# A change to a kernel

A Trainium2 kernel in raw Bass. Each change is traced through the code before it is run; then its result is given, and at the end why.

## The inputs

From the reference program:

~~~python
kernel_name = 'mk_lm_tower_d1_tok_ids4096_r4_4f096e'
~~~

The reference program's inputs, by name, type and shape:

~~~text
x: int32 [8, 512]
L0_tok_probs: float32 [8]
L0_tok_E_in: float32 [8, 50257, 32]
L0_tok_W_out: float32 [8, 1024, 32]
L0_attn_in_proj_w: float32 [1024, 4096]
L0_attn_conv_w: float32 [2048, 4]
L0_attn_conv_b: float32 [2048]
L0_attn_x_proj_w: float32 [96, 2048]
L0_attn_dt_proj_w: float32 [2048, 64]
L0_attn_dt_bias: float32 [2048]
L0_attn_A_log: float32 [2048, 16]
L0_attn_D_param: float32 [2048]
L0_attn_out_proj_w: float32 [1024, 2048]
L0_attn_dt_ln_w: float32 [64]
L0_attn_B_ln_w: float32 [16]
L0_attn_C_ln_w: float32 [16]
L0_ffn_W: float32 [1024, 1024]
L0_ffn_b: float32 [1024]
L0_ffn_A: float32 [64, 1024]
L0_ffn_B: float32 [1024, 64]
L0_ffn_gate_w: float32 [4, 1024]
L0_ffn_gate_b: float32 [4]
~~~

## The kernel

This version passes the check below. Parts that the changes do not touch are left out, as marked.

~~~python
from contextlib import ExitStack
import concourse.bass as bass
from concourse import mybir
ALU = mybir.AluOpType
ACT = mybir.ActivationFunctionType
AX = mybir.AxisListType
F32 = mybir.dt.float32
I32 = mybir.dt.int32
P = 128
TB = 4
GT = 4
HB = 2
# ... lines 13 to 18 left out
STEPS = 64
SLOTS = 4 * STEPS
# ... lines 21 to 39 left out
FOLD_SLOT = {at + m: (c, m) for c, at in FOLD_AT.items() for m in range(16)}
# ... lines 41 to 52 left out
A_TAP = {4 * (27 + c) + 1: c for c in range(16)}
A_SILU = {4 * (29 + 2 * q) + 2: q for q in range(8)}
A_SP = {slot + 5: gi for slot, gi in D_SLOT.items()}
V_S = {4 * h + (49 if tp else 42, 81)[half]: (tp, half) for tp, h in HALVES for half in range(2)}
V_M = {4 * (h + 20) + 3: tp for tp, h in HALVES}
V_SC = {4 * (h + 23) + 3: tp for tp, h in HALVES}
V_CH = {4 * (h + 24) + 3: tp for tp, h in HALVES}
V_ADD = {4 * h + (109, 126)[half]: (tp, half) for tp, h in HALVES for half in range(2)}
V_CONV = A_TAP
V_SUM = {slot + 7: gi for slot, gi in D_SLOT.items()}
V_E2, V_NORM, A_NORM, V_SCALE = 24, 4 * 45 + 2, 4 * 46, 4 * 47 + 2
P_E2, P_NORM = V_E2 + 5, A_NORM + 4
P_RS = {slot + 4: tp for slot, tp in A_RS.items()}
def dt_in_x(gn, g, i):
# ... lines 67 to 80 stand in the diff
    eng.wait_ge(sem, value)
class It:
    def __init__(self, b, nb):
        self.b = b
        self.nb = nb
        self.scan = 0 <= b < nb
        self.behind = 1 <= b <= nb
        self.ahead = b < nb - 1
        self.scan_before = 1 <= b <= nb
        self.ahead2 = b + 2 < nb
    def z_tiles(self):
        own = {slot: (self.b, tile) for slot, tile in Z_SLOT.items() if tile >= 4} if self.scan else {}
        if self.b == 0:
            own = {slot: (b, tile) for slot, (b, tile) in own.items() if tile >= 12}
# ... lines 95 to 98 left out
    def fills(self):
        b, rows = self.b, []
        if self.ahead:
            rows += [(slot, bank, (kind, b + 1)) for kind, slot in (("E1", E1_SLOT), ("E3", E3_SLOT)) for bank in "mx"]
            rows += [(E2_SLOT[2 * k], bank, ("E2", b + 1)) for k, bank in enumerate("mx")]
# ... lines 104 to 109 left out
        rows += [(slot, "mx"[dt_in_x(4 * b + g + 1, g, i)], ("D", 4 * b + g + 1, i)) for slot, (g, i) in D_SLOT.items()
# ... lines 111 to 117 left out
def orders(nb):
    rows = [("mx", (kind, 0)) for kind in ("E1", "E2", "E3")]
    rows += [("x", ("XP", 0)), ("m", ("B", 0))]
    rows += [("mx"[dt_in_x(0, 3, i)], ("D", 0, i)) for i in range(GT)]
    place = {("X", 0, c): c for c in range(16)}
    for b in range(nb + 1):
        rows += [(bank, key) for slot, bank, key in It(b, nb).fills()]
# ... lines 125 to 128 left out
    for banks, key in rows:
        for bank in banks:
            emptied[bank][key] = count[bank]
            if last[bank] is not None and last[bank][0] == "D":
                dt_before[bank][key] = GT * last[bank][1] + last[bank][2] + 1
            last[bank] = key
            if key[0] != "D":
                count[bank] += 1
# ... lines 137 to 140 left out
def build(nc, ids, ein, wout, probs_col, w_in, conv_w, conv_b, wx, dtw, dt_bias, a_log, d_par, ln_w,
          w_o, w_f, ag, bt, gate_b, out):
    NB, L, H = out.shape
# ... lines 144 to 146 left out
    N = a_log.shape[2]
# ... lines 148 to 153 left out
    GROUPS = DT // GT
    assert GROUPS * N == STEPS and L == TB * P
    m_dram = nc.dram_tensor("m_in", (2 * DT, P, 2 * P), F32, kind="Internal").ap()
    low_dram = nc.dram_tensor("low_spill", (NB, P, 2 * L), F32, kind="Internal").ap()
    xc_dram = nc.dram_tensor("xc_spill", (NB, DT, P, L), F32, kind="Internal").ap()
    sz_dram = nc.dram_tensor("silu_z_spill", (NB, DT, P, L), F32, kind="Internal").ap()
    y_dram = nc.dram_tensor("y_spill", (NB, DT, P, L), F32, kind="Internal").ap()
    b_dram = nc.dram_tensor("b_rows", (NB, 1, N * L), F32, kind="Internal").ap()
    bias_dram = nc.dram_tensor("dt_bias_row", (1, DT * P), F32, kind="Internal").ap()
    m_fill, x_fill, m_after_dt, x_after_dt, ring = orders(NB)
    by_place = {place: key for key, place in ring.items()}
    with ExitStack() as ctx:
        def sb(name, shape, dt=F32):
            return ctx.enter_context(nc.sbuf_tensor(name, shape, dt))
        def psum(name, shape):
            return ctx.enter_context(nc.psum_tensor(name, shape, F32))
        def sem(name):
            return ctx.enter_context(nc.semaphore(name))
# ... lines 172 to 174 left out
        low = sb("low", [P, TB, RANK])
        lowT = sb("lowT", [P, 2, TB, 2, P])
        lowTb = sb("lowTb", [P, HB, 2, P])
        idx = sb("idx", [P, TB], I32)
        wout_sb = sb("wout_sb", [P, 2, H])
        g_sb = sb("g_sb", [P, 2, RANK])
        wx_sb = sb("wx_sb", [P, DT, E])
        dtw_sb = sb("dtw_sb", [R + 1, L])
        ag_sb = sb("ag_sb", [P, KH, LC])
        bt_sb = sb("bt_sb", [LR + 2, H])
        res = sb("res", [P, HB, H])
        h2nT = sb("h2nT", [P, KH, LH])
        xmT = sb("xmT", [LR + 2, LH])
# ... lines 188 to 194 stand in the diff
        h_sb = sb("h_sb", [P, NH, L])
        b_row = sb("b_row", [P, 4, L])
        y_acc = sb("y_acc", [P, TB, GT * P])
        y_part = sb("y_part", [P, 2, GT * P])
        dtB = sb("dtB", [R + 1 + N, L])
        cz = sb("cz", [P, 2, 2, L])
        z_st = sb("z_st", [P, 2, 2, L])
        xm = sb("xm", [P, HB, LR + 2])
        bcn = sb("bcn", [P, TB, E + 1])
        bc_sq = sb("bc_sq", [P, TB, E + 1])
        c_now = sb("c_now", [P, TB, N])
# ... lines 206 to 212 stand in the diff
        d_sb = sb("d_sb", [P, DT])
        lnw_sb = sb("lnw_sb", [P, E + 1])
        eps_sb = sb("eps_sb", [P, 2])
        gb_sb = sb("gb_sb", [P, TB, NR])
        pc_sb = sb("pc_sb", [P, 2])
        var1 = sb("var1", [P, TB])
        rstd1 = sb("rstd1", [P, TB])
        stats2 = sb("stats2", [P, HB, 2, 6])
        mv2 = sb("mv2", [P, HB, 2])
        rstd2 = sb("rstd2", [P, HB])
        lnv2 = sb("lnv2", [P, HB])
        rms = sb("rms", [P, 3, TB])
        rms_sum = sb("rms_sum", [P, 3, TB])
        root1 = sb("root1", [P, 2, TB])
        root2 = sb("root2", [P, 2, HB])
        root3 = sb("root3", [P, 2, 3, TB])
        route = sb("route", [P, 3, HB, NR])
        route1 = sb("route1", [P, 4, HB])
        chunks = [h_sb[:, 0:8, :].rearrange("p i t -> p (i t)").rearrange("p (e d) -> p e d", e=4),
                  dt_sb[:, :, :, :].rearrange("p a i t -> p (a i t)").rearrange("p (e d) -> p e d", e=4),
# ... lines 233 to 238 left out
        hT_ps = psum("hT_ps", [P, 2, L])
        f_ps = psum("f_ps", [P, HB, L])
        m_ps = psum("m_ps", [P, L])
        x_ps = psum("x_ps", [P, L])
        x_bank = (dA_ps[:, 0, :], dA_ps[:, 1, :], hT_ps[:, 0, :], hT_ps[:, 1, :])
        w_loaded = [sem(f"w_loaded{j}") for j in range(4)]
        y_loaded = [sem(f"y_loaded{j}") for j in range(4)]
        m_loaded = [sem(f"m_loaded{j}") for j in range(4)]
        m_stored = [sem(f"m_stored{j}") for j in range(4)]
        chunk_loaded = [sem(f"chunk_loaded{j}") for j in range(3)]
        y_stored = [sem(f"y_stored{j}") for j in range(2)]
        b_loaded = [sem(f"b_loaded{j}") for j in range(4)]
        u_loaded = [sem(f"u_loaded{j}") for j in range(2)]
        first_stored = [sem(f"first_stored{j}") for j in range(4)]
        cz_stored = [sem(f"cz_stored{j}") for j in range(2)]
        z_stored = [sem(f"z_stored{j}") for j in range(2)]
        low_loaded = [sem(f"low_loaded{j}") for j in range(TB)]
        xcg_loaded, szg_loaded, dtw_loaded, idx_loaded, lowb_loaded, wf_loaded, bt_loaded = (
            sem(n) for n in ("xcg_loaded", "szg_loaded", "dtw_loaded", "idx_loaded", "lowb_loaded", "wf_loaded", "bt_loaded"))
        low_stored, out_stored, b_stored, bias_stored, consts, consts_w = (
            sem(n) for n in ("low_stored", "out_stored", "b_stored", "bias_stored", "consts", "consts_w"))
        hT_ready, back_mm, dt_mm, o_step, emb_mm, f_step, l3_mm, fl_mm, rt_mm, f_mm, e1_mm, e2_mm, e3_mm, x_mm, z_mm, xp_mm, bct_mm = (
            sem(n) for n in ("hT_ready", "back_mm", "dt_mm", "o_step", "emb_mm", "f_step", "l3_mm", "fl_mm", "rt_mm", "f_mm",
                             "e1_mm", "e2_mm", "e3_mm", "x_mm", "z_mm", "xp_mm", "bct_mm"))
# ... lines 263 to 270 stand in the diff
                             "rrms_near", "newton"))
        dev_done = sem("dev_done")
        e_chain, l_chain, conv_chain, sh_chain, rt_chain, bc_chain = (
            sem(n) for n in ("e_chain", "l_chain", "conv_chain", "sh_chain", "rt_chain", "bc_chain"))
        setup_v, setup_a, setup_p, wp_chain, wpc_ready, g_ready = (
            sem(n) for n in ("setup_v", "setup_a", "setup_p", "wp_chain", "wpc_ready", "g_ready"))
        exp_done, low_scaled, tap_done, silu_done, zsilu_done, sp_chain, sp_done, exp_scores, sums_copied, wt_evac, st_evac = (
            sem(n) for n in ("exp_done", "low_scaled", "tap_done", "silu_done", "zsilu_done", "sp_chain", "sp_done",
                             "exp_scores", "sums_copied", "wt_evac", "st_evac"))
        mul_done, dtu_done, yg_done = (sem(n) for n in ("mul_done", "dtu_done", "yg_done"))
        NCONST = 11
        before_first = It(-1, NB)
        block = ctx.enter_context(nc.Block())
        def pair_at(ba, q):
            return z_st[:, q % 2, :, :] if ba == 0 and q % 4 >= 2 else cz[:, q % 2, :, :]
        def run(step):
            for b in range(NB + 1):
                for s in range(STEPS):
                    step(It(b, NB), s)
        @block.sync
        def _(sp):
            def load_w(bb, pos, src):
# ... lines 293 to 295 left out
                elif prev % 24 < 16:
# ... lines 297 to 322 left out
            def load_dtw(gn):
                ge(sp, dt_mm, 4 * gn)
                gi = gn % GROUPS
                sp.dma_start(dtw_sb[0:R, :], dtw[:, gi * L:(gi + 1) * L]).then_inc(dtw_loaded, 16)
                sp.dma_start(dtw_sb[R:R + 1, :], bias_dram[:, gi * L:(gi + 1) * L]).then_inc(dtw_loaded, 16)
            def load_u(gn, gi, bn):
                ge(sp, mul_done, 64 * (gn - 1))
# ... lines 330 to 341 left out
            def load_idx(bn):
                for tb in range(TB):
                    ge(sp, low_loaded[tb], 16 * bn)
                sp.dma_start(idx[:, :], ids[bn]).then_inc(idx_loaded, 16)
            def step(it, s):
                bb = it.b - 1
                z_tiles = it.z_tiles()
                for slot in range(4 * s, 4 * s + 4):
                    if it.behind and slot in O_SLOT and O_SLOT[slot][3] == 0:
# ... lines 351 to 354 left out
                        elif half == 0:
# ... lines 356 to 422 left out
        def _(pool):
            nc.gpsimd.memset(zero_sb, 0.0).then_inc(setup_p, 1)
            pool.wait_ge(setup_p, 1)
            nc.gpsimd.affine_select(out=ident[:, :], in_=zero_sb, compare_op=ALU.not_equal, fill=1.0, base=0,
# ... lines 427 to 441 left out
            def delta(gn, i):
                p = gn % 2
                pool.wait_ge(dt_done, 4 * gn + i + 1)
                if i == 0:
                    pool.wait_ge(u_loaded[p], 8 * (gn - p) + 16)
                nc.gpsimd.tensor_tensor(u_sb[:, p, i, :], u_sb[:, p, i, :], dt_sb[:, p, i, :], ALU.mult) \
                    .then_inc(dtu_done, 1)
            def add_part(S):
                tb = TB - 1
                if S < 0 or S % 16 in (0, 15):
                    return
                pool.wait_ge(part_scaled, scaled_count(S) + 1)
                if S % 16 > 1:
                    pool.wait_ge(part_added, pool_count(S - 1) + 1)
                nc.gpsimd.tensor_tensor(y_acc[:, tb, :], y_acc[:, tb, :], y_part[:, S % 2, :], ALU.add).then_inc(part_added, 1)
            def add_parts(S):
                if (S - 3) % 16 != 14:
# ... lines 459 to 464 stand in the diff
                    steps_taken[0] += 1
                    ins.then_inc(newton, 1)
                    pool.wait_ge(newton, steps_taken[0])
                then(nc.gpsimd.tensor_tensor(tmp, v, y, ALU.mult))
                then(nc.gpsimd.tensor_tensor(tmp, tmp, y, ALU.mult))
                then(nc.gpsimd.tensor_scalar(tmp, tmp, -0.5, 1.5, ALU.mult, ALU.add))
                return nc.gpsimd.tensor_tensor(y, y, tmp, ALU.mult)
            def plus(out, v, times, eps):
                steps_taken[0] += 1
                nc.gpsimd.tensor_scalar(out, v, times, eps, ALU.mult, ALU.add).then_inc(newton, 1)
            def first_root(ba):
                pool.wait_ge(rstd1_near, 2 * ba + 2)
                plus(root1[:, 0, :], var1[:, :], 1.0, EPS_LN)
                pool.wait_ge(newton, steps_taken[0])
                closer(rstd1[:, :], root1[:, 0, :], root1[:, 1, :]).then_inc(rstd1_done, 1)
            def second_root(bb, tp):
                at = 2 * bb + tp
                pool.wait_ge(rstd2_near, at + 1)
# ... lines 483 to 485 left out
                pool.wait_ge(rstd2_done, at + 1)
                ge(pool, rt_mm, at)
                nc.gpsimd.tensor_tensor(xm[:, :, LR], root2[:, 0, :], rstd2[:, :], ALU.mult).then_inc(dev_done, 1)
            def project_root(ba):
                pool.wait_ge(rrms_near, ba + 1)
                plus(root3[:, 0, 0, :], rms_sum[:, 0, :], 1.0 / R, EPS_RMS)
                plus(root3[:, 0, 1:3, :], rms_sum[:, 1:3, :], 1.0 / N, EPS_RMS)
                pool.wait_ge(newton, steps_taken[0])
                closer(rms[:, :, :], root3[:, 0, :, :], root3[:, 1, :, :]).then_inc(rrms_done, 1)
            def step(it, s):
                S, g, n = STEPS * it.b + s, s // 16, s % 16
                G = GROUPS * it.b + g
                if it.behind and not it.scan and s < 2:
                    add_parts(S)
                if it.scan:
                    pool.wait_ge(b_loaded[s % 4], 16 * (16 * it.b + s // 4 + 1))
                    for i in range(GT):
# ... lines 503 to 508 stand in the diff
                            .then_inc(mul_done, 1)
                for slot in range(4 * s, 4 * s + 4):
                    if it.behind and slot in P_RS:
                        second_root(it.b - 1, P_RS[slot])
                    if it.ahead and slot == P_E2:
                        first_root(it.b + 1)
                    if it.ahead and slot == P_NORM:
                        project_root(it.b + 1)
                if n in (2, 4) and (it.scan if g else it.scan_before):
                    for k in range(2):
                        i = n - 2 + k
                        pool.wait_ge(gate_done, 4 * (G - 1) + i + 1)
                        if k == 0:
                            pool.wait_ge(szg_loaded, 16 * (2 * (G - 1) + n // 2))
# ... lines 523 to 526 left out
                if it.ahead2 and GATHER_AT <= s < GATHER_AT + 2 * TB and (s - GATHER_AT) % 2 == 0:
                    gather(it.b + 2, (s - GATHER_AT) // 2)
            for tb in range(TB):
                gather(0, tb)
            first_root(0)
            for tb in range(TB):
                gather(1, tb)
            project_root(0)
            for i in range(GT):
# ... lines 536 to 538 left out
        def _(pe):
            def weights_turned():
                pe.wait_ge(setup_p, 8)
                pe.wait_ge(wpc_ready, 2)
                banks = (f_ps[:, 0, :], f_ps[:, 1, :], m_ps[:, :], x_ps[:, :])
                for q, bank in enumerate(banks):
                    for hk in (2 * q, 2 * q + 1):
                        for k in range(2):
                            mm = nc.tensor.transpose(bank[:, ((hk % 2) * 2 + k) * P:((hk % 2) * 2 + k + 1) * P],
                                                     wpc[:, k, hk * P:(hk + 1) * P], ident[:, :])
                    mm.then_inc(wt_mm, 1)
            def gram():
                pe.wait_ge(wt_evac, 4)
                for k in range(2):
                    for hk in range(KH):
                        mm = nc.tensor.matmul(m_ps[:, k * RANK:(k + 1) * RANK], wpcT[:, hk, k * P:(k + 1) * P], wpcT[:, hk, :],
                                              start=(hk == 0), stop=(hk == KH - 1))
                mm.then_inc(g_mm, 1)
            def m_empty(key):
                if key in m_after_dt:
                    pe.wait_ge(dt_done, m_after_dt[key])
                else:
                    ge(pe, m_free, m_fill[key])
            def x_empty(key):
                if key in x_after_dt:
                    pe.wait_ge(dt_done, x_after_dt[key])
# ... lines 565 to 578 left out
                    mm = nc.tensor.matmul(f_ps[:, 0, 0:LC], ones_sb[:, :], ag_sb[:, k, :], start=(k == 0), stop=(k == KH - 1))
                mm.then_inc(ag_mm, 1)
            def fold_rows(c, k, hk):
                if hk == 0:
                    if k == 0:
                        pe.wait_ge(chunk_loaded[chunk_at[c]], 16 * (chunk_at[:c].count(chunk_at[c]) + 1))
                    ge(pe, st_evac, 2 * (c - 1) + k + 1)
                mm = nc.tensor.matmul(f_ps[:, k, :].rearrange("p (e d) -> p e d", e=4), wpcT[:, hk, k * P:(k + 1) * P],
                                      chunks[chunk_at[c]][:, :, hk * P:(hk + 1) * P], start=(hk == 0), stop=(hk == KH - 1))
                if hk == KH - 1:
                    mm.then_inc(chunk_mm, 1)
            def states_transposed(it, s, tb):
                S, G = STEPS * it.b + s, GROUPS * it.b + s // 16
                if tb == 0:
# ... lines 593 to 600 stand in the diff
                    pe.wait_ge(stt_done, stt_count(S, tb - 2) + 1)
                for i in range(GT):
                    mm = nc.tensor.transpose(hT_ps[:, tb % 2, i * P:(i + 1) * P],
                                             h_sb[:, (4 * S + i) % NH, tb * P:(tb + 1) * P], ident[:, :])
                mm.then_inc(hT_ready, 1)
            def y_back(it, s, half):
                G = GROUPS * it.b + s // 16
                for i in (2 * half, 2 * half + 1):
                    if i == 0:
                        pe.wait_ge(stt_done, stt_count(STEPS * it.b + s, 0))
                    elif i >= 2:
                        pe.wait_ge(gate_done, 4 * (G - 1) + i - 1)
                    for tb in range(TB):
                        mm = nc.tensor.transpose(hT_ps[:, i % 2, tb * P:(tb + 1) * P], y_acc[:, tb, i * P:(i + 1) * P],
                                                 ident[:, :])
                    mm.then_inc(back_mm, 1)
            def dt_raw(gn, g, i):
                if i == 0:
                    pe.wait_ge(dtw_loaded, 32 * (gn + 1))
                if dt_in_x(gn, g, i):
                    x_empty(("D", gn, i))
                else:
                    m_empty(("D", gn, i))
                bank = x_ps if dt_in_x(gn, g, i) else m_ps
                nc.tensor.matmul(bank[:, :], dtw_sb[:, i * P:(i + 1) * P], dtB[0:R + 1, :], start=True, stop=True) \
# ... lines 626 to 658 left out
            def rank_scores(bb, tp, m):
# ... lines 660 to 665 left out
                for k in range(2 * (m % 4), 2 * (m % 4) + 2):
                    mm = nc.tensor.matmul(x_ps[:, tb * LC:(tb + 1) * LC], h2nT[:, k, tb * P:(tb + 1) * P],
# ... lines 668 to 682 left out
            def mask_turned(bb, tp):
                pe.wait_ge(routed, 2 * bb + tp + 1)
                pe.wait_ge(dev_done, 2 * bb + tp + 1)
                m_empty(("T", bb, tp))
                for tb in range(HB):
                    mm = nc.tensor.transpose(m_ps[0:LR + 2, tb * P:(tb + 1) * P], xm[:, tb, :], ident[:, :])
# ... lines 689 to 698 left out
            def low_turned(ba, kind, ready):
                m_empty((kind, ba))
                x_empty((kind, ba))
                for tb in range(TB):
                    bank = m_ps if tb < 2 else x_ps
                    for k in range(2):
                        mm = nc.tensor.transpose(bank[:, ((tb % 2) * 2 + k) * P:((tb % 2) * 2 + k + 1) * P],
                                                 low[:, tb, k * P:(k + 1) * P], ident[:, :])
                mm.then_inc(ready, 1)
            def low_plain(ba):
                for tb in range(TB):
# ... lines 710 to 714 left out
            def low_gram(ba, tb):
# ... lines 716 to 718 left out
                bank = m_ps if tb < 2 else x_ps
                for k in range(2):
                    mm = nc.tensor.matmul(bank[:, (tb % 2) * RANK:(tb % 2 + 1) * RANK], lowT[:, ba % 2, tb, k, :], g_sb[:, k, :],
                                          start=(k == 0), stop=(k == 1))
                if tb == TB - 1:
                    mm.then_inc(e2_mm, 1)
            def in_rows(kind, batch, tile, bank, done):
# ... lines 726 to 728 left out
                for k in range(2):
                    mm = nc.tensor.matmul(bank, m_ring[:, j, k * P:(k + 1) * P], lowT[:, batch % 2, :, k, :],
                                          start=(k == 0), stop=(k == 1))
                mm.then_inc(done, 1)
            def x_rows(ba, c):
                m_empty(("X", ba, c))
                in_rows("X", ba, c, m_ps[:, :], x_mm)
            def z_rows(bz, tile):
                if z_in_x(tile):
                    x_empty(("Z", bz, tile))
                    in_rows("Z", bz, tile, x_ps[:, :], z_mm)
                else:
                    m_empty(("Z", bz, tile))
                    in_rows("Z", bz, tile, m_ps[:, :], z_mm)
            def xp_rows(ba, q, tb):
# ... lines 744 to 747 left out
                for c in (2 * q, 2 * q + 1):
                    mm = nc.tensor.matmul(x_ps[:, tb * E:(tb + 1) * E], pair_at(ba, q)[:, c % 2, tb * P:(tb + 1) * P],
                                          wx_sb[:, c, :], start=(c == 0 and tb == 0), stop=(c == 15),
                                          skip_group_check=True)
                if tb == TB - 1:
                    mm.then_inc(xp_mm, 1)
            def bc_turned(ba):
                pe.wait_ge(bc_done, ba + 1)
                m_empty(("B", ba))
                for k in range(TB):
                    mm = nc.tensor.transpose(m_ps[0:R + 1 + N, k * P:(k + 1) * P], bcn[:, k, 0:R + 1 + N], ident[:, :])
# ... lines 759 to 801 left out
            def fill_at(it, at):
                if at + LAG < SLOTS:
                    fill(it, at + LAG)
                elif it.b < NB:
                    fill(It(it.b + 1, NB), at + LAG - SLOTS)
            def step(it, s):
# ... lines 808 to 813 left out
                for tb in range(TB):
# ... lines 815 to 825 left out
            def xp_pair(q):
                for tb in range(TB):
# ... lines 828 to 835 left out
            for tb in range(TB):
# ... lines 837 to 842 left out
            nc.tensor.transpose(hT_ps[0:DT, 1, 0:P], dtb_sb[:, :], ident[:, :]).then_inc(bias_mm, 1)
# ... lines 844 to 864 left out
            for i in range(GT):
                dt_raw(0, 3, i)
            run(step)
        @block.vector
        def _(dve):
            def linked(chain, at, ins):
                ins.then_inc(chain, 1)
                dve.wait_ge(chain, at)
            def accumulate(S, tb):
                n = S % 16
                dve.wait_ge(hT_ready, 4 * S + tb + 1)
                if n == 0:
                    nc.vector.tensor_scalar(y_acc[:, tb, :], hT_ps[:, tb % 2, :], c_now[:, tb, n:n + 1], None, ALU.mult) \
                        .then_inc(stt_done, 1)
# ... lines 879 to 884 stand in the diff
                                                   scalar=c_now[:, tb, n:n + 1], in1=y_acc[:, tb, :],
                                                   op0=ALU.mult, op1=ALU.add).then_inc(stt_done, 1)
            def gate(it, s, i):
                G = GROUPS * it.b + s // 16 - 1
                gp = (s // 16 - 1) % GROUPS
                dve.wait_ge(back_mm, 4 * G + i + 1)
                if i == 0:
                    dve.wait_ge(xcg_loaded, 16 * (G + 1))
                nc.vector.scalar_tensor_tensor(out=xcg[:, i, :], in0=xcg[:, i, :], scalar=d_sb[:, 4 * gp + i:4 * gp + i + 1],
                                               in1=hT_ps[:, i % 2, :], op0=ALU.mult, op1=ALU.add).then_inc(gate_done, 1)
# ... lines 895 to 901 stand in the diff
                for k, bank in enumerate((m_ps, x_ps)):
                    v = bank[:, :].rearrange("p (b r) -> p b r", b=2)
                    nc.vector.tensor_tensor(v, v, low[:, 2 * k:2 * k + 2, :], ALU.mult).then_inc(e_chain, 1)
                dve.wait_ge(e_chain, 2 * ba + 2)
                ge(dve, rstd1_done, ba)
                for k, (bank, done) in enumerate(((m_ps, m_free), (x_ps, x_free))):
                    nc.vector.tensor_reduce(var1[:, 2 * k:2 * k + 2], bank[:, :].rearrange("p (b r) -> p b r", b=2), AX.X, ALU.add) \
                        .then_inc(done, 1)
            def second_stats(bb, tp, half):
                dve.wait_ge(f_free, f_fill(bb, tp, F_O + half) + 1)
                for tb in range(HB):
                    nc.vector.bn_stats(stats2[:, tb, half, :], res[:, tb, half * L:(half + 1) * L]).then_inc(l_chain, 1)
            def second_moments(bb, tp):
                dve.wait_ge(l_chain, 4 * (2 * bb + tp) + 2 * HB)
# ... lines 916 to 920 left out
            def add_rows(bb, tp, half):
                dve.wait_ge(f_mm, 4 * bb + 2 * tp + half + 1)
                for tb in range(HB):
                    ins = nc.vector.scalar_tensor_tensor(out=res[:, tb, half * L:(half + 1) * L], in0=f_ps[:, tb, :],
                                                         scalar=rstd2[:, tb:tb + 1], in1=res[:, tb, half * L:(half + 1) * L],
                                                         op0=ALU.mult, op1=ALU.add)
                ins.then_inc(f_free, 1)
            def conv(ba, c, bank, done):
                base = 2 * (16 * ba + c)
                row = pair_at(ba, c // 2)[:, c % 2, :]
                dve.wait_ge(tap_done, 16 * ba + c + 1)
                for j in (1, 2):
                    linked(conv_chain, base + j, nc.vector.scalar_tensor_tensor(
                        out=row[:, j:L], in0=bank[:, 0:L - j], scalar=cw_sb[:, c, 3 - j:4 - j], in1=row[:, j:L],
                        op0=ALU.mult, op1=ALU.add))
                nc.vector.scalar_tensor_tensor(out=row[:, 3:L], in0=bank[:, 0:L - 3], scalar=cw_sb[:, c, 0:1], in1=row[:, 3:L],
                                               op0=ALU.mult, op1=ALU.add).then_inc(done, 1)
            def scores(bb, tp):
                base = 3 * (2 * bb + tp)
                dve.wait_ge(x_free, x_fill["FL", bb, tp] + 1)
                dve.wait_ge(rstd2_done, 2 * bb + tp + 1)
                linked(sh_chain, base + 1, nc.vector.tensor_tensor(route[:, 0, :, :], fl_sb[:, :, LR:LC],
                                                                   rstd2[:, :].unsqueeze(2).to_broadcast([P, HB, NR]), ALU.mult))
                linked(sh_chain, base + 2, nc.vector.tensor_tensor(route[:, 0, :, :], route[:, 0, :, :], gb_sb[:, 0:HB, :],
                                                                   ALU.add))
                linked(sh_chain, base + 3, nc.vector.tensor_reduce(route1[:, 0, :], route[:, 0, :, :], AX.X, ALU.max))
                nc.vector.tensor_tensor(route[:, 0, :, :], route[:, 0, :, :],
                                        route1[:, 0, :].unsqueeze(2).to_broadcast([P, HB, NR]), ALU.subtract) \
                    .then_inc(shifted, 1)
            def choose(bb, tp):
                base = 10 * (2 * bb + tp)
                ex, pr, mk = route[:, 1, :, :], route[:, 0, :, :], route[:, 2, :, :]
                total, top, inv = route1[:, 1, :], route1[:, 2, :], route1[:, 3, :]
                at = [base]
                def then(ins):
                    at[0] += 1
                    linked(rt_chain, at[0], ins)
                dve.wait_ge(exp_scores, 2 * bb + tp + 1)
                then(nc.vector.tensor_reduce(total, ex, AX.X, ALU.add))
# ... lines 960 to 973 left out
                ins.then_inc(routed, 1)
            cuts = ((0, R), (R + 1, R + 1 + N), (R + 1 + N, E + 1))
            def project_squares(ba):
                x = x_ps[:, 0:TB * E].rearrange("p (b c) -> p b c", b=TB)
                dve.wait_ge(xp_mm, 8 * ba + 8)
                ge(dve, c_copied, ba)
# ... lines 980 to 984 left out
                for k, (lo, hi) in enumerate(cuts):
                    ins = nc.vector.tensor_reduce(rms_sum[:, k, :], bc_sq[:, :, lo:hi], AX.X, ALU.add)
                ins.then_inc(rms_done, 1)
            def project_scale(ba):
                dve.wait_ge(rrms_done, ba + 1)
                for k, (lo, hi) in enumerate(cuts):
                    ins = nc.vector.tensor_tensor(bc_sq[:, :, lo:hi], bcn[:, :, lo:hi],
                                                  rms[:, k, :].unsqueeze(2).to_broadcast([P, TB, hi - lo]), ALU.mult)
                linked(bc_chain, 3 * ba + 3, ins)
                nc.vector.tensor_tensor(bcn[:, :, :], bc_sq[:, :, :], lnw_sb[:, :].unsqueeze(1).to_broadcast([P, TB, E + 1]), ALU.mult) \
                    .then_inc(bc_done, 1)
            def beside(it, slot):
# ... lines 997 to 1008 left out
                if it.ahead:
# ... lines 1010 to 1015 left out
                    if slot in V_CONV:
                        conv(ba, V_CONV[slot], m_ps, m_free)
# ... lines 1018 to 1021 left out
                if it.b == 0 and slot == AG_SLOT + 7:
                    dve.wait_ge(ag_mm, 1)
                    nc.vector.scalar_tensor_tensor(out=ag_sb[:, :, :], in0=f_ps[:, 0, 0:LC].unsqueeze(1).to_broadcast([P, KH, LC]),
                                                   scalar=-1.0 / H, in1=ag_sb[:, :, :], op0=ALU.mult, op1=ALU.add).then_inc(ag_done, 1)
            def step(it, s):
                S, n = STEPS * it.b + s, s % 16
                last = it.scan if s else it.scan_before
                earlier = it.scan if s > 1 else it.scan_before
                for i in range(GT):
                    if it.scan:
                        dve.wait_ge(exp_done, 4 * S + i + 1)
                        dve.wait_ge(mul_done, 4 * S + i + 1)
                        if i < 2:
                            ge(dve, hT_ready, 4 * (S - 2 + i))
                        nc.vector.tensor_tensor_scan(h_sb[:, (4 * S + i) % NH, :], dA_ps[:, i % 2, :], dBx[:, (4 * S + i) % NX, :], 0.0,
                                                     ALU.mult, ALU.add).then_inc(scan_done, 1)
                    if i < LAG and earlier and by_vector(S - 2, LAG + i):
                        accumulate(S - 2, LAG + i)
                    if i >= LAG and last and n != 1 and by_vector(S - 1, i - LAG):
# ... lines 1041 to 1045 left out
                if s == 1 and it.scan:
                    dve.wait_ge(bc_done, it.b + 1)
                    nc.vector.tensor_copy(c_now[:, :, :], bcn[:, :, R + 1 + N:E + 1]).then_inc(c_copied, 1)
                    dve.wait_ge(c_copied, it.b + 1)
# ... lines 1050 to 1056 left out
            linked(wp_chain, 3, nc.vector.tensor_reduce(var1[:, 0:2], wout_sb[:, :, :], AX.X, ALU.add))
            linked(wp_chain, 4, nc.vector.tensor_scalar(var1[:, 0:2], var1[:, 0:2], -1.0 / H, None, ALU.mult))
            for k in range(2):
                nc.vector.tensor_scalar(wpc[:, k, :], wout_sb[:, k, :], var1[:, k:k + 1], None, ALU.add).then_inc(wpc_ready, 1)
# ... lines 1061 to 1068 left out
            for i in range(GT):
# ... lines 1070 to 1072 left out
        def _(act):
            def weights_turned():
                banks = (f_ps[:, 0, :], f_ps[:, 1, :], m_ps[:, :], x_ps[:, :])
                for q, bank in enumerate(banks):
                    act.wait_ge(wt_mm, q + 1)
                    nc.scalar.activation(wpcT[:, 2 * q:2 * q + 2, :], bank.rearrange("p (h j) -> p h j", h=2), ACT.Copy) \
                        .then_inc(wt_evac, 1)
                act.wait_ge(g_mm, 1)
                nc.scalar.activation(g_sb[:, :, :], m_ps[:, :].rearrange("p (k r) -> p k r", k=2), ACT.Copy, scale=1.0 / H) \
                    .then_inc(g_ready, 1)
            def fold_stored(c, k):
                at = 2 * c + k
                j = at % 4
                act.wait_ge(chunk_mm, at + 1)
                ge(act, m_stored[j], 16 * (at // 4))
                nc.scalar.activation(folded[:, j, :], f_ps[:, k, :], ACT.Copy).then_inc(st_evac, 1)
                act.wait_ge(st_evac, at + 1)
# ... lines 1090 to 1099 stand in the diff
                    nc.scalar.activation(tmp, tmp, ACT.Exp, scale=-1.0).then_inc(sp_chain, 1)
                else:
                    act.wait_ge(sp_chain, base + 2)
                    nc.scalar.activation(tmp, tmp, ACT.Ln, bias=1.0).then_inc(sp_done, 1)
            def softplus_parts(gn, g, i):
                for part in range(3):
                    softplus_part(gn, g, i, part)
            def sums_kept(half):
                act.wait_ge(sums_mm, half + 1)
                nc.scalar.activation(bt_sb[LR:LR + 2, half * L:(half + 1) * L], f_ps[LR:LR + 2, half, :], ACT.Copy) \
                    .then_inc(sums_copied, 1)
                if half:
                    act.wait_ge(sums_copied, 2)
                    act.dma_start(bt_sb[LR:LR + 1, :], bt[LR:LR + 1, :]).then_inc(bt_loaded, 16)
            def b_broadcast(b, s):
                S, n, j = STEPS * b + s, s % 16, s % 4
# ... lines 1116 to 1120 left out
            def tap(ba, c, bank):
# ... lines 1122 to 1126 left out
                elif c % 2 == 0 and q >= 4:
                    act.wait_ge(first_stored[q % 4], 16 * (q // 4))
                    act.wait_ge(xp_mm, q - 3)
                nc.scalar.activation(pair_at(ba, q)[:, c % 2, :], bank, ACT.Identity, scale=cw_sb[:, c, 3:4],
# ... lines 1131 to 1138 left out
            def z_copied(bz, tile):
# ... lines 1140 to 1146 left out
                if z_in_x(tile):
                    nc.scalar.activation(z_st[:, q % 2, tile % 2, :], x_ps[:, :], ACT.Copy).then_inc(x_free, 1)
                else:
                    nc.scalar.activation(z_st[:, q % 2, tile % 2, :], m_ps[:, :], ACT.Copy).then_inc(m_free, 1)
# ... lines 1151 to 1155 left out
                        act.wait_ge(m_free, m_fill["Z", bz, tile] + 1)
                nc.scalar.activation(z_st[:, q % 2, :, :], z_st[:, q % 2, :, :], ACT.Silu).then_inc(zsilu_done, 1)
                nc.scalar.preload_act_table_set(EXP_LN_SET)
                act.wait_ge(zsilu_done, 8 * bz + q + 1)
                act.dma_start(sz_dram[bz:bz + 1, 2 * q:2 * q + 2, :, :].rearrange("o i p t -> p (o i) t"),
                              z_st[:, q % 2, :, :]).then_inc(z_stored[q % 2], 16)
            def scale_part(S):
                tb, b, n = TB - 1, S // STEPS, S % 16
                if n == 0:
                    act.wait_ge(c_copied, b + 1)
                    ge(act, back_mm, 4 * (S // 16))
                else:
                    ge(act, part_added, pool_count(S) if n == 1 else pool_count(S - 1))
# ... lines 1169 to 1174 stand in the diff
                    ge(act, z_mm, 16 * (ba - 1))
                    nc.scalar.activation(lowT[:, ba % 2, 0:2, :, :], m_ps[:, :].rearrange("p (b k t) -> p b k t", b=2, k=2),
                                         ACT.Copy).then_inc(m_free, 1)
                    return
                nc.scalar.activation(lowT[:, ba % 2, 2:4, :, :], x_ps[:, :].rearrange("p (b k t) -> p b k t", b=2, k=2),
                                     ACT.Copy).then_inc(x_free, 1)
                act.wait_ge(m_free, m_fill["E1", ba] + 1)
                act.wait_ge(x_free, x_fill["E1", ba] + 1)
                act.dma_start(low_dram[ba], lowT[:, ba % 2, :, :, :].rearrange("p b k t -> p (b k t)")).then_inc(low_stored, 16)
            def low_roots(ba):
                act.wait_ge(m_free, m_fill["E2", ba] + 1)
                act.wait_ge(x_free, x_fill["E2", ba] + 1)
                ge(act, low_scaled, ba)
                nc.scalar.activation(rstd1[:, :], var1[:, :], ACT.Ln, bias=eps_sb[:, 0:1]).then_inc(rstd1_near, 1)
                act.wait_ge(rstd1_near, 2 * ba + 1)
                nc.scalar.activation(rstd1[:, :], rstd1[:, :], ACT.Exp, scale=-0.5).then_inc(rstd1_near, 1)
            def low_times(ba, half):
                if half == 0:
                    act.wait_ge(rstd1_done, ba + 1)
                for tb in (2 * half, 2 * half + 1):
                    ins = nc.scalar.activation(low[:, tb, :], low[:, tb, :], ACT.Copy, scale=rstd1[:, tb:tb + 1])
                if half:
                    ins.then_inc(low_scaled, 1)
            def normed_copied(ba, half):
                if half == 0:
                    act.wait_ge(e3_mm, ba + 1)
                    act.wait_ge(low_stored, 16 * (ba + 1))
                    nc.scalar.activation(lowT[:, ba % 2, 0:2, :, :], m_ps[:, :].rearrange("p (b k t) -> p b k t", b=2, k=2),
                                         ACT.Copy).then_inc(m_free, 1)
                    return
                nc.scalar.activation(lowT[:, ba % 2, 2:4, :, :], x_ps[:, :].rearrange("p (b k t) -> p b k t", b=2, k=2),
                                     ACT.Copy).then_inc(x_free, 1)
            def bc_copied(ba):
                act.wait_ge(bct_mm, ba + 1)
                ge(act, b_stored, 16 * ba)
                nc.scalar.activation(dtB[:, :], m_ps[0:R + 1 + N, :], ACT.Copy).then_inc(m_free, 1)
                act.wait_ge(m_free, m_fill["B", ba] + 1)
                act.dma_start(b_dram[ba:ba + 1, 0, :].rearrange("o (n t) -> (o n) t", n=N), dtB[R + 1:R + 1 + N, :]).then_inc(b_stored, 16)
            def rows_copied(bb, tp, half, tb):
# ... lines 1214 to 1216 left out
                ins = nc.scalar.activation(res[:, tb, half * L:(half + 1) * L], f_ps[:, tb, :], ACT.Copy)
                if tb == HB - 1:
                    ins.then_inc(f_free, 1)
            def rows_scale(bb, tp):
                at = 2 * bb + tp
                act.wait_ge(mv2_done, at + 1)
                ge(act, f_free, f_fill(bb, tp, F_O))
                ge(act, rt_mm, at)
                nc.scalar.activation(lnv2[:, :], mv2[:, :, 1], ACT.Ln, bias=eps_sb[:, 0:1]).then_inc(root_chain, 1)
                nc.scalar.activation(xm[:, :, LR + 1], mv2[:, :, 0], ACT.Copy, scale=-1.0)
                act.wait_ge(root_chain, at + 1)
                nc.scalar.activation(rstd2[:, :], lnv2[:, :], ACT.Exp, scale=-0.5).then_inc(rstd2_near, 1)
            def project_roots(ba):
                act.wait_ge(rms_done, ba + 1)
                nc.scalar.activation(rms[:, 0, :], rms_sum[:, 0, :], ACT.Ln, scale=1.0 / R, bias=eps_sb[:, 1:2])
                nc.scalar.activation(rms[:, 1:3, :], rms_sum[:, 1:3, :], ACT.Ln, scale=1.0 / N, bias=eps_sb[:, 1:2]).then_inc(rrms_chain, 1)
                act.wait_ge(rrms_chain, ba + 1)
                nc.scalar.activation(rms[:, :, :], rms[:, :, :], ACT.Exp, scale=-0.5).then_inc(rrms_near, 1)
            def turned_copied(bb, tp, j):
# ... lines 1236 to 1242 left out
                nc.scalar.activation(h2nT[:, 4 * (j % 2):4 * (j % 2) + 4, tb * P:(tb + 1) * P],
                                     f_ps[:, j % 2, :].rearrange("p (k t) -> p k t", k=4), ACT.Copy).then_inc(f_free, 1)
            def scores_copied(bb, tp):
                act.wait_ge(fl_mm, 2 * bb + tp + 1)
                ge(act, routed, 2 * bb + tp)
                nc.scalar.activation(fl_sb[:, :, :], x_ps[:, 0:HB * LC].rearrange("p (b c) -> p b c", b=HB),
                                     ACT.Copy).then_inc(x_free, 1)
            def beside(it, slot):
                bb, ba = it.b - 1, it.b + 1
                if it.behind:
# ... lines 1253 to 1261 left out
                    if slot in A_EXP:
                        act.wait_ge(shifted, 2 * bb + A_EXP[slot] + 1)
                        nc.scalar.activation(route[:, 1, :, :], route[:, 0, :, :], ACT.Exp).then_inc(exp_scores, 1)
                    if slot in A_XM:
# ... lines 1266 to 1268 left out
                        nc.scalar.activation(xmT[:, :], m_ps[0:LR + 2, 0:LH], ACT.Copy).then_inc(m_free, 1)
# ... lines 1270 to 1274 left out
                if it.ahead:
# ... lines 1276 to 1285 left out
                    if slot in A_TAP:
                        tap(ba, A_TAP[slot], m_ps[:, :])
# ... lines 1288 to 1298 left out
                z_tiles, z_late = it.z_tiles(), It(it.b - 1, NB).z_tiles() if it.b else {}
                if slot - 6 in z_tiles:
                    z_copied(*z_tiles[slot - 6])
                if slot - 6 + SLOTS in z_late:
                    z_copied(*z_late[slot - 6 + SLOTS])
                z_silus = A_ZS if it.b else A_ZS_FIRST
                if slot in z_silus and it.scan:
                    z_silu(it.b, z_silus[slot])
                for part in range(3):
                    if slot - part in A_SP:
                        g, i = A_SP[slot - part]
                        if it.scan if g < 3 else it.ahead:
                            softplus_part(GROUPS * it.b + g + 1, g, i, part)
                if it.b == 0 and slot - 6 in SUMS_SLOT and SUMS_SLOT[slot - 6][1] == KH - 1:
                    sums_kept(SUMS_SLOT[slot - 6][0])
            def step(it, s):
# ... lines 1315 to 1320 stand in the diff
                        if n == 0:
                            act.wait_ge(dt_done, 4 * G + i + 1)
                        ge(act, scan_done, 4 * S + i - 1)
                        if S == 0 and i < 2:
                            act.wait_ge(p_free, 16)
                        nc.scalar.activation(dA_ps[:, i % 2, :], dt_sb[:, g % 2, i, :], ACT.Exp,
                                             scale=a_sb[:, 4 * g + i, n:n + 1]).then_inc(exp_done, 1)
                    beside(it, 4 * s + i)
                if s + 3 < STEPS:
                    if it.scan:
                        b_broadcast(it.b, s + 3)
                elif it.ahead:
                    b_broadcast(it.b + 1, s + 3 - STEPS)
                if n in (3, 5) and (it.scan if g else it.scan_before):
# ... lines 1335 to 1364 left out
            nc.scalar.activation(dtB[0:DT, 0:P], hT_ps[0:DT, 1, 0:P], ACT.Copy).then_inc(bias_copied, 1)
# ... lines 1366 to 1395 left out
            for i in range(1, GT):
                softplus_parts(0, 3, i)
            run(step)
            act.wait_ge(out_stored, 16 * 2 * NB)
def kernel(**inputs):
# ... lines 1401 to 1428 left out
    for name, v in laid.items():
        arrays[name] = _np.ascontiguousarray(v)
        args.append(nc.dram_tensor(name, v.shape, _mybir.dt.from_np(v.dtype), kind="ExternalInput").ap())
# ... lines 1432 to 1435 left out
~~~

## The check

Each version is built for the chip and then run in the instruction-level simulator with its race detector on. The run must end, and the outputs must be finite and agree with the reference within bounds. A version can fail by a data race, a semaphore race, a deadlock, NaN or inf, wrong values, a read of memory that it has not written, or a refusal by the build. The simulator fills memory that was never written with NaN and refuses most reads of bytes that still belong to an earlier tile.

## Change 1, to the kernel above

~~~diff
--- before.py
+++ after.py
@@ -67,14 +67,22 @@
     return g == 1 or (i >= 2 if g == 3 and gn else g in (0, 3) and i % 2 == 1)
 def z_in_x(tile):
     return tile in (1, 3, 5, 7, 9, 12, 14)
+THIRD = (26, 27, 28, 29, 30, 33, 34, 35, 36, 37, 38, 39, 40)
+def by_vector(S, tb):
+    if tb == TB - 2:
+        return S % STEPS not in THIRD
+    return tb < TB - 1 or S % 16 == 15
+SUMS_BEFORE = [0]
+for at in range(TB * STEPS):
+    SUMS_BEFORE.append(SUMS_BEFORE[at] + by_vector(at // TB, at % TB))
 def stt_count(S, tb):
-    return 49 * (S // 16) + 3 * (S % 16) + tb
+    return SUMS_BEFORE[-1] * (S // STEPS) + SUMS_BEFORE[TB * (S % STEPS) + tb]
+def third_count(S):
+    return len(THIRD) * (S // STEPS) + sum(s < S % STEPS for s in THIRD)
 def scaled_count(S):
     return 15 * (S // 16) + S % 16
 def pool_count(S):
     return 14 * (S // 16) + S % 16 - 1
-def by_vector(S, tb):
-    return tb < TB - 1 or S % 16 == 15
 def ge(eng, sem, value):
     if value <= 0:
         return
@@ -188,7 +196,8 @@
         fl_sb = sb("fl_sb", [P, HB, LC])
         dt_sb = sb("dt_sb", [P, 2, GT, L])
         u_sb = sb("u_sb", [P, 2, GT, L])
-        sp_tmp = sb("sp_tmp", [P, 2, L])
+        sp_tmp = sb("sp_tmp", [P, L])
+        y_third = sb("y_third", [P, GT * P])
         xcg = sb("xcg", [P, GT, L])
         szg = sb("szg", [P, 2, L])
         dBx = sb("dBx", [P, NX, L])
@@ -206,7 +215,7 @@
         a_sb = sb("a_sb", [P, DT, N])
         ident = sb("ident", [P, P])
         ones_sb = sb("ones_sb", [P, P])
-        zero_sb = sp_tmp[:, 0, 0:P]
+        zero_sb = sp_tmp[:, 0:P]
         cw_sb = sb("cw_sb", [P, DT, 4])
         cb_sb = sb("cb_sb", [P, DT])
         dtb_sb = sb("dtb_sb", [P, DT])
@@ -263,8 +272,8 @@
         wt_mm, g_mm, chunk_mm, sums_mm, ag_mm, ag_done, bias_mm, bias_copied = (
             sem(n) for n in ("wt_mm", "g_mm", "chunk_mm", "sums_mm", "ag_mm", "ag_done", "bias_mm", "bias_copied"))
         m_free, x_free, f_free, p_free = sem("m_free"), sem("x_free"), sem("f_free"), sem("p_free")
-        scan_done, stt_done, part_scaled, part_added, gate_done, routed, shifted, bc_done, c_copied, dt_done = (
-            sem(n) for n in ("scan_done", "stt_done", "part_scaled", "part_added", "gate_done", "routed", "shifted", "bc_done",
+        scan_done, stt_done, part_scaled, part_added, third_scaled, third_added, gate_done, routed, shifted, bc_done, c_copied, dt_done = (
+            sem(n) for n in ("scan_done", "stt_done", "part_scaled", "part_added", "third_scaled", "third_added", "gate_done", "routed", "shifted", "bc_done",
                              "c_copied", "dt_done"))
         var1_done, mv2_done, rms_done, rstd1_done, rstd2_done, rrms_done, root_chain, rrms_chain, rstd1_near, rstd2_near, rrms_near, newton = (
             sem(n) for n in ("var1_done", "mv2_done", "rms_done", "rstd1_done", "rstd2_done", "rrms_done", "root_chain", "rrms_chain", "rstd1_near", "rstd2_near",
@@ -459,6 +468,16 @@
                     add_part(S - 3)
                 if (S - 2) % 16 == 14:
                     add_part(S - 2)
+            def add_third(S):
+                tb = TB - 2
+                if S < 0 or by_vector(S, tb):
+                    return
+                pool.wait_ge(third_scaled, third_count(S) + 1)
+                if by_vector(S - 1, tb):
+                    pool.wait_ge(stt_done, stt_count(S - 1, tb) + 1)
+                else:
+                    pool.wait_ge(third_added, third_count(S))
+                nc.gpsimd.tensor_tensor(y_acc[:, tb, :], y_acc[:, tb, :], y_third[:, :], ALU.add).then_inc(third_added, 1)
             steps_taken = [0]
             def closer(y, v, tmp):
                 def then(ins):
@@ -503,6 +522,7 @@
                         if n == 0:
                             pool.wait_ge(dtu_done, 4 * G + i + 1)
                         if i == 3:
+                            add_third(S - 3)
                             add_parts(S)
                         ge(pool, scan_done, 4 * S + i + 1 - NX)
                         nc.gpsimd.tensor_tensor(dBx[:, (4 * S + i) % NX, :], u_sb[:, g % 2, i, :], b_row[:, s % 4, :], ALU.mult) \
@@ -593,8 +613,10 @@
                     pe.wait_ge(scan_done, 4 * S + 4)
                 if s % 16 == 0 and tb < 2:
                     ge(pe, gate_done, 4 * (G - 1) + tb + 3)
+                elif tb == 0 and by_vector(S - 1, TB - 2):
+                    pe.wait_ge(stt_done, stt_count(S - 1, 2) + 1)
                 elif tb == 0:
-                    pe.wait_ge(stt_done, stt_count(S - 1, 2) + 1)
+                    pe.wait_ge(third_scaled, third_count(S - 1) + 1)
                 elif tb == 1:
                     pe.wait_ge(part_scaled, scaled_count(S - 1) + 1)
                 else:
@@ -879,6 +901,8 @@
                 else:
                     if tb == TB - 1:
                         dve.wait_ge(part_added, pool_count(S - 1) + 1)
+                    elif not by_vector(S - 1, tb):
+                        dve.wait_ge(third_added, third_count(S))
                     else:
                         dve.wait_ge(stt_done, stt_count(S - 1, tb) + 1)
                     nc.vector.scalar_tensor_tensor(out=y_acc[:, tb, :], in0=hT_ps[:, tb % 2, :],
@@ -895,7 +919,7 @@
             def softplus_sum(gn, g, i):
                 bank = x_ps if dt_in_x(gn, g, i) else m_ps
                 dve.wait_ge(sp_done, 4 * gn + i + 1)
-                nc.vector.scalar_tensor_tensor(out=dt_sb[:, gn % 2, i, :], in0=bank[:, :], scalar=0.0, in1=sp_tmp[:, i % 2, :],
+                nc.vector.scalar_tensor_tensor(out=dt_sb[:, gn % 2, i, :], in0=bank[:, :], scalar=0.0, in1=sp_tmp[:, :],
                                                op0=ALU.max, op1=ALU.add).then_inc(dt_done, 1)
             def first_moments(ba):
                 dve.wait_ge(e2_mm, ba + 1)
@@ -1090,10 +1114,10 @@
                 act.dma_start(m_dram[4 * c:4 * c + 4, :, k * P:(k + 1) * P].rearrange("e p d -> p e d"),
                               folded[:, j, :].rearrange("p (e d) -> p e d", e=4)).then_inc(m_stored[j], 16)
             def softplus_part(gn, g, i, part):
-                bank, tmp, base = x_ps if dt_in_x(gn, g, i) else m_ps, sp_tmp[:, i % 2, :], 2 * (4 * gn + i)
+                bank, tmp, base = x_ps if dt_in_x(gn, g, i) else m_ps, sp_tmp[:, :], 2 * (4 * gn + i)
                 if part == 0:
                     act.wait_ge(dt_mm, 4 * gn + i + 1)
-                    ge(act, dt_done, 4 * gn + i - 1)
+                    ge(act, dt_done, 4 * gn + i)
                     nc.scalar.activation(tmp, bank[:, :], ACT.Abs).then_inc(sp_chain, 1)
                 elif part == 1:
                     act.wait_ge(sp_chain, base + 1)
@@ -1169,6 +1193,12 @@
                 act.wait_ge(hT_ready, 4 * S + tb + 1)
                 nc.scalar.activation(y_acc[:, tb, :] if n == 0 else y_part[:, S % 2, :], hT_ps[:, tb % 2, :], ACT.Copy,
                                      scale=c_now[:, tb, n:n + 1]).then_inc(part_scaled, 1)
+            def scale_third(S):
+                tb, n = TB - 2, S % 16
+                ge(act, third_added, third_count(S))
+                act.wait_ge(hT_ready, 4 * S + tb + 1)
+                nc.scalar.activation(y_third[:, :], hT_ps[:, tb % 2, :], ACT.Copy,
+                                     scale=c_now[:, tb, n:n + 1]).then_inc(third_scaled, 1)
             def low_copied(ba, half):
                 if half == 0:
                     act.wait_ge(e1_mm, ba + 1)
@@ -1315,6 +1345,8 @@
                 S, g, n = STEPS * it.b + s, s // 16, s % 16
                 G = GROUPS * it.b + g
                 for i in range(GT):
+                    if i == 1 and 0 <= S - 2 < NB * STEPS and not by_vector(S - 2, TB - 2):
+                        scale_third(S - 2)
                     if i == 2 and 0 <= S - 2 < NB * STEPS and not by_vector(S - 2, TB - 1):
                         scale_part(S - 2)
                     if it.scan:
~~~

### Trace

1. The diff, in order.
- Helpers: `THIRD` (13 steps), a new `by_vector`, the prefix table `SUMS_BEFORE`, a new `stt_count`, `third_count`.
- SBUF: `sp_tmp` goes from [P,2,L] to [P,L]; `y_third` [P,512] is new; `zero_sb` is re-sliced.
- Semaphores `third_scaled` and `third_added` are new.
- Pool: `add_third(S - 3)` at i == 3.
- PE: the tb == 0 wait splits between `stt_done` and `third_scaled`.
- DVE: `accumulate` gets a `third_added` wait; `softplus_sum` reads the single `sp_tmp`.
- ACT: `softplus_part` waits for `dt_done` 4gn+i; `scale_third(S - 2)` runs at i == 1.

2. Space: `sp_tmp` gives back 512*4 = 2048 bytes per partition and `y_third` takes 2048. The net is zero. Two more semaphores come out of the 256 on the core, of which some are reserved.

3. Does `stt_count` match DVE's issue order? DVE step S issues (S-2,2), (S-2,3), (S-1,0), (S-1,1), so sums come in (S,tb) order. That is the order of the table. Group 0: 15 steps of 3 and one of 4 give 49, as in the old formula. Steps 26 to 30 drop five, so stt_count(32,0) = 98-5 = 93. Steps 33 to 40 drop eight more. A whole batch is 196-13 = 183, used as the multiplier for S // 64. Order and totals agree. `by_vector(S - 1, ...)` at S%64 = 0 looks at 63, which is vector.

4. The Pool chain on y_acc[:,2,:]. S=26: `third_scaled` >= 0+1 and, as 25 is vector, `stt_done` >= stt_count(25,2)+1, the increment of exactly (25,2). S=27: `third_scaled` >= 2 and `third_added` >= 1. S=30: 5 and 4. DVE at 31 sees `not by_vector(30, 2)` and waits `third_added` >= third_count(31) = 5. S=33 waits for (32,2) on DVE; S=40 waits 13 and 12; DVE at 41 waits 13. In batch 1 each gains 13. Every handover between DVE and Pool has its wait, including Pool after Pool, where the Trainium skill's GPSIMD page says consecutive instructions are no barrier.

5. Who writes `y_third` before its read? `scale_third` writes all 512 columns and increments `third_scaled`; Pool waits for that count. Overwrite: S=27 waits `third_added` >= 1, the add that read S=26. S=33 waits 5. One buffer is enough. Both operands of the Pool add are SBUF; the PSUM read stays on ACT, which may read PSUM.

6. PSUM bank hT_ps[:,0]. Can PE write it while ACT reads tb 2? For tb=0 of S=27, `by_vector(26,2)` is false, so PE waits `third_scaled` >= third_count(26)+1 = 1. For S=31 it is third_count(30)+1 = 5. For S=41 it is 13. The s%16 == 0 branch comes first only at 32, 48 and so on; step 31's tb 2 is vector. PE writing tb 1 or 3 uses bank 1. ACT's own read waits `hT_ready` 4S+3, the tb=2 transpose. The bank is handed over in both directions.

7. `c_now`: ACT reads it from step 26, after `scale_part` at n == 0 waited `c_copied` >= b+1 earlier on that queue. The next write of c_now on DVE follows its wait for 13 adds, each add following its scale. That closes.

8. `y_back` reads y_acc[:,2] after `stt_done` reaches stt_count(S,0). At 32 that covers (31,2), which itself waited for five adds. At 48, (41,2) covers the rest. Transitively ordered.

9. Can the new waits form a cycle? ACT step S, i=1 waits for add_third(S-3), which Pool does in its step S at i=3, after mul(S,0..2). mul(S,2) needs `scan_done` 4S+3-NX. NX is in a left-out line; any NX of 2 or more asks for at most scan (S,0), whose exp ACT has already issued. b_row for S was requested by ACT at step S-3. The add needs the scale of S-3, done at ACT step S-1. No cycle there.

10. DVE step 33 waits at i=0, after scan (33,0), for the add of 30, done in Pool step 33 at i=3. It needs scans no further than (33,0) again. Step 43 with the add of 40 is alike. Pool's n == 2 block in step 34 waits for gates; PE's first transposes of step 32 already need `gate_done` for i=2 and 3, so those gates come early.

11. PE against ACT: hT(S-2,2) needs the sum (S-2,0), which DVE issues at step S-1, i=2, using exps from ACT step S-1. ACT asks for it at step S, i=1. PE's tb 0 of S-1 then waits for this scale, and DVE wants that tb only at step S, i=2, after exps (S,1) and (S,2). Exp (S,2) follows on ACT once hT(S-2,3) is also there, which needs (S-2,1) from step S-1. `exp` (S,2) asks for scan (S,0) only. The chain moves forward. Fill positions on PE are partly in left-out lines, but the new ACT wait stands one slot before the existing one, for a transpose one place earlier.

12. Softplus with one buffer. Part 0 of i waits `dt_done` >= 4gn+i, every earlier sum, so the overwrite is ordered after DVE's read. Could it block itself? ACT runs parts at D+5, D+6, D+7, and DVE sums at D+7. If the next D slot were D+1 or D+2, part 0 of i+1 would precede part 2 of i on ACT, and wait for ever. `D_SLOT` is in left-out lines. For g == 1 all four tiles use x_ps, and `x_empty` makes the next fill wait for the previous sum, so spacing there must already be wide. For g == 0, banks alternate, so printed lines do not fix it. In the prologue `softplus_parts` runs tile by tile and DVE's loop of GT follows in order; i=1 waits for sum 0.

13. `zero_sb` keeps the bytes it had, the first P columns of the old half 0, which tile 0's Abs wrote before too. Its ordering is unaltered.

14. Weighing: sums are the same terms in the same order, so values hold. No unordered access was found. The open risk is the D slot spacing for g == 0; no printed line shows it too small. The riskiest new access is ACT's write of `y_third`, closed by `ge(act, third_added, third_count(S))`. The forecast is that the version passes.

Verdict before the run: it passes the check (chance of passing: 85 in 100).

### Result

The version passed the check. It also gave the right result on a Trainium2 chip.

## Why change 1 passed

A near version deadlocked:

~~~text
DeadlockException: Deadlock detected!
simulate(): machine quiescent with 37 timeline(s) still parked — deadlock:
  core 0 I-11572: parked on SemWait { wait: SyncWait { sync_type: semaphore, id: 185, ant_name: Some("third_scaled"), wait_mode: sem_ge_imm, wait_value: Some(5), wait_reg: None }, receive_overhead_ns: 29 }
  core 0 I-222: parked on SemWait { wait: SyncWait { sync_type: semaphore, id: 165, ant_name: Some("x_mm"), wait_mode: sem_ge_imm, wait_value: Some(23), wait_reg: None }, receive_overhead_ns: 0 }
[cut]
~~~

From that version to this one:

~~~diff
--- before.py
+++ after.py
@@ -523,6 +523,6 @@
                             pool.wait_ge(dtu_done, 4 * G + i + 1)
                         if i == 3:
+                            add_third(S - 3)
                             add_parts(S)
-                            add_third(S - 3)
                         ge(pool, scan_done, 4 * S + i + 1 - NX)
                         nc.gpsimd.tensor_tensor(dBx[:, (4 * S + i) % NX, :], u_sb[:, g % 2, i, :], b_row[:, s % 4, :], ALU.mult) \
~~~

The riskiest place is the end of a group on Pool. At S = 32, `add_parts(S)` adds step 29's part. Since (32 - 2) % 16 == 14, it also calls `add_part(S - 2)`, which waits `part_scaled` >= scaled_count(30) + 1 = 30. ACT gives that increment in its step 32 at `i == 2`. One place earlier, at `i == 1`, ACT runs `scale_third(30)`, whose `ge(act, third_added, third_count(S))` asks for 4, the adds of 26 to 29.

Here `add_third(S - 3)` stands before `add_parts(S)`. Pool therefore adds step 29 first, `third_added` reaches 4, and ACT passes on to `scale_part(30)`.

The near version swaps the two lines. Pool then waits for a part that ACT scales only after `scale_third(30)`, and ACT waits for an add that Pool has queued behind that wait. `third_scaled` stays at 4. The message shows I-11572 waiting for 5, the value that PE's tb 0 of step 31 and Pool's `add_third(30)` ask for. It is likely the PE wait, as Pool is held in step 32. The `x_mm` wait is likely a follower.

The rule comes from the code: each queue passes its waits in order, and this order closes or opens the ring. The Pool and ACT waits themselves are not in the cut message.

The trace in hindsight. The outcome was forecast correctly. Step 9 came nearest: it paired ACT's `i == 1` wait with `add_third(S-3)` and rightly said "No cycle there". It never set that add against `add_parts(S)`, nor tried S = 32, where `add_part(30)` needs ACT's next place. So the deciding line order went untested, and step 14 named the D slot spacing as the open risk and the `y_third` write as the riskiest new access instead. The recounts hold: 93, 183, and waits 5, 12 and 13. Steps 9, 11 and 12 leaned on left-out lines: `NX`, the PE fill positions and `D_SLOT`. The pass settles for the simulator, and the correct chip run for the chip, that the single `sp_tmp` does not block itself.

To carry over. When a change adds a second scale-and-add hand-off between two in-order queues, compare the order of both hand-offs on each queue, at the steps where one of them runs early, such as `add_part(S - 2)` at a group's end.
